# A change to a kernel

A Trainium2 kernel in raw Bass. Each change is traced through the code before it is run; then its result is given, and at the end why.

## The inputs

From the reference program:

~~~python
kernel_name = 'mk_flamingo_gated_d2_seqx_r8_b1e6e2'
~~~

The reference program's inputs, by name, type and shape:

~~~text
x: float32 [4, 256, 256]
ctx_512: float32 [4, 256, 64]
g_xattn: float32 [2]
g_ffn: float32 [2]
L0_xattn_Wq: float32 [64, 64]
L0_xattn_Wk: float32 [64, 64]
L0_xattn_gamma_raw: float32 []
L0_ffn_Wr: float32 [16, 256]
L0_ffn_br: float32 [16]
L0_ffn_W1: float32 [1024, 256]
L0_ffn_W2: float32 [256, 1024]
L1_xattn_Wq: float32 [2048, 256]
L1_xattn_w_kc_q: float32 [16, 128, 192]
L1_xattn_w_kc_kv: float32 [16, 128, 64]
L1_xattn_W_qr: float32 [16, 192, 64]
L1_xattn_W_kr: float32 [16, 64, 64]
L1_xattn_Wo: float32 [256, 2048]
L1_ffn_router_w: float32 [32, 256]
L1_ffn_e_bias: float32 [32]
L1_ffn_W_gate: float32 [32, 256, 128]
L1_ffn_W_up: float32 [32, 256, 128]
L1_ffn_W_down: float32 [32, 128, 256]
L1_ffn_shared_gate: float32 [256, 256]
L1_ffn_shared_up: float32 [256, 256]
L1_ffn_shared_down: float32 [256, 256]
~~~

## The kernel

This version passes the check below. Parts that the changes do not touch are left out, as marked.

~~~python
from contextlib import ExitStack
import concourse.bass as bass
import numpy as np
from concourse import mybir
F32 = mybir.dt.float32
F16 = mybir.dt.float16
ALU = mybir.AluOpType
ACT = mybir.ActivationFunctionType
AX = mybir.AxisListType
P = 128
B, S, D = 4, 256, 256
T = B * S
NT = T // P
# ... lines 14 to 21 left out
H, HK, DQ, R = 16, 128, 192, 64
HALF = DQ // 2
PAIRS = H // 2
# ... lines 25 to 36 left out
class Norm:
    def __init__(self, sem, name, size):
        self.size = size
        self.stats, self.aggr, self.var = sem(name + "_stats"), sem(name + "_aggr"), sem(name + "_var")
        self.std, self.rstd, self.xn = sem(name + "_std"), sem(name + "_rstd"), sem(name + "_xn")
def norm_stats(dve, g, nm, q):
# ... lines 43 to 49 left out
    dve.tensor_scalar(g.var[:, n * q:n * q + n], g.mv[:, n * q:n * q + n, 1], LN_EPS, None,
                      ALU.add).then_inc(nm.var, 1)
# ... lines 52 to 55 left out
def norm_inverse(dve, g, nm, q):
    n = nm.size
    dve.wait_ge(nm.std, q + 1)
    dve.reciprocal(g.rstd[:, n * q:n * q + n], g.std[:, n * q:n * q + n]).then_inc(nm.rstd, 1)
def norm_apply(eng, g, nm, q):
    n = nm.size
    eng.wait_ge(nm.rstd, q + 1)
    for t in range(n * q, n * q + n):
        eng.tensor_scalar(g.XN[:, t, :], g.X[:, t, :], g.mv[:, t, 0:1], g.rstd[:, t:t + 1],
                          ALU.subtract, ALU.mult).then_inc(nm.xn, 1)
# ... lines 66 to 72 left out
FOLDS = 6
FOLD_SPLIT = (0, 1, 5)
UP = 64.0
UPW = 256.0
UPP = 256.0
# ... lines 78 to 143 left out
def stage_first_layer(nc, g, i):
    with ExitStack() as ctx:
        sb = lambda name, shape, dt=F32: ctx.enter_context(nc.sbuf_tensor(name, shape, dt))
        sem = lambda name: ctx.enter_context(nc.semaphore(name))
# ... lines 148 to 183 left out
        d_x, d_ctx, d_wqk, d_raw, d_rope = map(sem, ["d_x", "d_ctx", "d_wqk", "d_raw", "d_rope"])
        d_w1, d_w2, d_wr, d_br, d_sh = map(sem, ["d_w1", "d_w2", "d_wr", "d_br", "d_sh"])
        id_zero, id_ok, kv_mul, kv_sum, kv_ok, kvp_ok, lg_fill = map(
            sem, ["id_zero", "id_ok", "kv_mul", "kv_sum", "kv_ok", "kvp_ok", "lg_fill"])
        filled, hi_ok, emptied, at_ps = map(sem, ["filled", "hi_ok", "emptied", "at_ps"])
        tanh_ok, gam_ok, max_ok, rep_ok, a_ok, xa_ok = map(
            sem, ["tanh_ok", "gam_ok", "max_ok", "rep_ok", "a_ok", "xa_ok"])
        sim_ok, mix_ok, split_ok, fold_a, fold_b = map(sem, ["sim_ok", "mix_ok", "split_ok", "fold_a", "fold_b"])
        (xt_ps, xt_ok, lg_ps, lg_ok, top_ok, mark_ok, mk_ok, h_ps, gelu_ok, mask_ps, ms_ok, ht_ok, y_ps, x2_ok,
         x2t_ps, xh_ok, xl_ok) = map(
            sem, ["xt_ps", "xt_ok", "lg_ps", "lg_ok", "top_ok", "mark_ok", "mk_ok", "h_ps", "gelu_ok", "mask_ps",
                  "ms_ok", "ht_ok", "y_ps", "x2_ok", "x2t_ps", "xh_ok", "xl_ok"])
        n0, n1, n2 = Norm(sem, "n0", NT), Norm(sem, "n1", 2), Norm(sem, "n2", 2)
# ... lines 197 to 211 left out
        with nc.Block() as block:
            @block.sync
            def _(sp):
# ... lines 215 to 235 left out
                for r in range(2, 4):
                    sp.wait_ge(filled, N_FOLD + FOLDS * (r - 1))
                    load_pair(sp, g, i, r, r % 2)
            @block.gpsimd
            def _(pool):
# ... lines 241 to 253 left out
                pool.tensor_tensor(lt(kc), lt(CT), tab(ck, 0, DC), ALU.mult).then_inc(kv_mul, 1)
                pool.tensor_tensor(lt(ks)[:, :, :, 0:q], lt(CT)[:, :, :, q:DC], tab(sk, 0, q),
                                   ALU.mult).then_inc(kv_mul, 1)
                pool.tensor_tensor(lt(ks)[:, :, :, q:DC], lt(CT)[:, :, :, 0:q], tab(sk, q, DC),
                                   ALU.mult).then_inc(kv_mul, 1)
                pool.wait_ge(kv_mul, 3)
                pool.tensor_tensor(g.KV[:, :, 0, :], kc[:, :, :], ks[:, :, :], ALU.add).then_inc(kv_sum, 1)
# ... lines 261 to 264 left out
                for t in range(NT):
                    pool.tensor_scalar(XA[:, t, :], g.X[:, t, :], mix[:, 1, t:t + 1], mix[:, 2, t:t + 1],
                                       ALU.mult, ALU.add).then_inc(xa_ok, 1)
                def masked(b, n):
# ... lines 269 to 273 left out
                    pool.tensor_tensor(HT[b % 2][:, 2 * n:2 * n + 2, :], GL[u % 2][:, :, :], MS[u % 2][:, :, :],
                                       ALU.mult).then_inc(ht_ok, 1)
                pool.wait_ge(kvp_ok, 1)
                pool.tensor_tensor(g.KVP[:, 1, :, :], g.KV[:, :, 0, :], g.KVP[:, 0, :, :],
                                   ALU.subtract).then_inc(kvp_ok, 1)
                def fold_second(k):
                    r, f = k // FOLDS, k % FOLDS
                    if f in FOLD_SPLIT:
# ... lines 282 to 285 left out
                        pool.tensor_tensor(lo, FS[:, 0:w], hi, ALU.subtract).then_inc(fold_b, 1)
# ... lines 287 to 292 left out
            def _(pe):
# ... lines 294 to 374 left out
                def fold(k):
                    r, f = k // FOLDS, k % FOLDS
                    wait_empty(pe, N_FOLD + k - (2 if f >= 4 else 4))
                    if f == 0:
                        pe.wait_ge(g.d_w[r], DW)
                    fold_product(pe, g, r, f, fold_bank(k)).then_inc(filled, 1)
                def mask(b, n):
# ... lines 382 to 384 left out
                    for o in range(2):
                        for j in range(2):
                            for c in range(2):
                                block_no = 2 * (2 * n + o) + c
                                pick = MK[:, 2 * b + j, block_no:block_no + 1].broadcast_to([P, BLK])
                                mm = pe.matmul(g.ps[BLK * c:BLK * c + BLK, MB, S * o + j * P:S * o + (j + 1) * P],
# ... lines 391 to 408 left out
                for k in range(FOLDS):
                    if k == FOLDS // 2:
                        symmetric(0)
                    fold(k)
                for b in range(B):
# ... lines 414 to 416 left out
                    if b == 0:
                        for k in range(FOLDS, 2 * FOLDS):
                            fold(k)
                    norm_turn(pe, g, n1, b, g.ps[:, TB, :]).then_inc(xt_ps, 1)
                    pe.wait_ge(xt_ok, b + 1)
                    if b == 0:
                        wait_empty(pe, N_FOLD + 2 * FOLDS - 1)
# ... lines 424 to 429 left out
                    for n in range(UNITS):
# ... lines 431 to 433 left out
                        for o in range(2):
                            for k in range(KT):
                                mm = pe.matmul(g.ps[:, HB + u % 2, S * o:S * o + S],
# ... lines 437 to 454 left out
            def _(act):
# ... lines 456 to 458 left out
                def context(h):
                    act.activation(CTT[:, 512 * h:512 * h + 512], bank(N_CTX[h])[0:DC, :],
                                   ACT.Copy).then_inc(emptied, 1)
                def projection(h):
                    act.activation(V[:, 512 * h:512 * h + 512], bank(N_V[h])[0:DC, :], ACT.Copy,
                                   scale=1.0 / 16.0).then_inc(emptied, 1)
                def similarity(b):
                    o = bank(N_SIM[b])
                    act.activation(SIM[:, 2 * b:2 * b + 2, :], o, ACT.Copy).then_inc(sim_ok, 1)
                    act.activation(SIG[:, 2 * b:2 * b + 2, :], o, ACT.Sigmoid).then_inc(emptied, 1)
                context(0)
                act.activation(GT[:, :], bank(N_G)[0:DC, 0:DC], ACT.Copy).then_inc(emptied, 1)
# ... lines 471 to 480 left out
                for k in range(KT):
                    for h in range(2):
                        act.activation(W1T[:, k, 512 * h:512 * h + 512], bank(N_W1 + 2 * k + h),
                                       ACT.Copy).then_inc(emptied, 1)
                for q in range(4):
                    act.activation(W2T[:, 2 * q:2 * q + 2, :], bank(N_W2 + q), ACT.Copy).then_inc(emptied, 1)
                o = bank(N_WR)
                act.activation(WrT[:, :, :], o[:, 0:KT * NBLK], ACT.Copy)
                act.activation(g.rwT[:, :, :], o[:, S:S + KT * E], ACT.Copy).then_inc(emptied, 1)
                for h in range(2):
                    act.activation(g.KH[:, 512 * h:512 * h + 512], bank(N_KV + h), ACT.Copy,
                                   scale=-1.0).then_inc(hi_ok, 1)
                for n in range(3):
                    act.activation(g.shT[:, n, :, :], bank(N_SH + n), ACT.Copy,
                                   scale=UPW if n == 2 else 1.0).then_inc(emptied, 1)
                def fold(k):
                    r, f = k // FOLDS, k % FOLDS
                    act.wait_ge(filled, N_FOLD + k + 1)
                    o = fold_bank(k)
                    if f in FOLD_SPLIT:
                        w = 2 * DQ if f < 2 else D
                        fold_keep(act, g, r, r, f, o).then_inc(fold_a, 1)
                        split_no = len(FOLD_SPLIT) * r + FOLD_SPLIT.index(f)
                        if split_no >= 1:
                            act.wait_ge(fold_b, split_no)
                        act.activation(FS[:, 0:w], o[:, 0:w], ACT.Copy, scale=UP).then_inc(emptied, 1)
                    else:
                        fold_keep(act, g, r, r, f, o).then_inc(emptied, 1)
# ... lines 509 to 516 left out
                def mask(b, n):
                    u = UNITS * b + n
                    act.wait_ge(mask_ps, u + 1)
                    act.activation(MS[u % 2][:, :, :], g.ps[:, MB, :], ACT.Copy).then_inc(ms_ok, 1)
                def second_norm(b):
                    act.wait_ge(x2t_ps, b + 1)
                    act.activation(g.XH[:, :, S * b:S * b + S], g.ps[:, UB, :].rearrange("p (k s) -> p k s", k=KT),
                                   ACT.Copy).then_inc(xh_ok, 1)
                for k in range(FOLDS):
                    fold(k)
                for b in range(B):
                    norm_root(act, g, n1, b)
                    if b == 0:
                        for k in range(FOLDS, 2 * FOLDS):
                            fold(k)
                    act.wait_ge(xt_ps, b + 1)
                    act.activation(XT[b % 2][:, :, :], g.ps[:, TB, :], ACT.Copy).then_inc(xt_ok, 1)
# ... lines 534 to 544 left out
            def _(dve):
                def first(b):
                    dve.wait_ge(at_ps, b + 1)
                    dve.wait_ge(xa_ok, 2 * b + 2)
                    for j in range(2):
                        t = 2 * b + j
                        dve.scalar_tensor_tensor(out=g.X[:, t, :], in0=g.ps[:, AB, S * j:S * j + S],
                                                 scalar=gam[:, 3:4], in1=XA[:, t, :], op0=ALU.mult,
                                                 op1=ALU.add).then_inc(g.x_done, 1)
                    dve.wait_ge(g.x_done, 2 * b + 2)
                    norm_stats(dve, g, n1, b)
                def route(b):
# ... lines 557 to 561 left out
                    dve.tensor_tensor(LG[:, t, FILL:], g.ps[:, AB, 0:2 * NBLK].rearrange("p (t n) -> p t n", t=2),
                                      br[:, :].unsqueeze(1).broadcast_to([P, 2, NBLK]), ALU.add).then_inc(lg_ok, 1)
# ... lines 564 to 573 left out
                def second(b):
                    dve.wait_ge(y_ps, b + 1)
                    for j in range(2):
                        t = 2 * b + j
                        dve.scalar_tensor_tensor(out=g.X[:, t, :], in0=g.ps[:, YB, D * j:D * j + D],
                                                 scalar=g.gate[:, 2:3], in1=g.X[:, t, :], op0=ALU.mult,
                                                 op1=ALU.add).then_inc(x2_ok, 1)
                    dve.wait_ge(x2_ok, 2 * b + 2)
                    norm_stats(dve, g, n2, b)
                def rest(b):
                    dve.wait_ge(xh_ok, b + 1)
                    dve.tensor_tensor(g.XL[:, :, S * b:S * b + S], g.ps[:, UB, :].rearrange("p (k s) -> p k s", k=KT),
                                      g.XH[:, :, S * b:S * b + S], ALU.subtract).then_inc(xl_ok, 1)
                def kv_rest():
                    for h in range(2):
                        dve.wait_ge(hi_ok, h + 1)
                        dve.scalar_tensor_tensor(out=g.KL[:, 512 * h:512 * h + 512], in0=g.ps[:, (N_KV + h) % 4, :],
                                                 scalar=-1.0, in1=g.KH[:, 512 * h:512 * h + 512], op0=ALU.mult,
                                                 op1=ALU.subtract).then_inc(split_ok, 1)
                def mixture():
                    dve.wait_ge(tanh_ok, 2)
                    dve.tensor_scalar(gam[:, 1:2], gam[:, 0:1], -1.0, 1.0, ALU.mult, ALU.add).then_inc(gam_ok, 1)
                    dve.tensor_scalar(gam[:, 3:4], gam[:, 0:1], g.gate[:, 0:1], 0.5, ALU.mult,
                                      ALU.mult).then_inc(gam_ok, 1)
                    norm_inverse(dve, g, n0, 0)
                    dve.wait_ge(gam_ok, 2)
                    dve.tensor_scalar(gam[:, 2:3], gam[:, 1:2], g.gate[:, 0:1], None, ALU.mult).then_inc(gam_ok, 1)
                    dve.wait_ge(gam_ok, 3)
                    dve.wait_ge(n0.rstd, 1)
                    dve.tensor_scalar(mix[:, 0, :], g.rstd[:, :], gam[:, 2:3], None, ALU.mult).then_inc(mix_ok, 1)
                    dve.wait_ge(mix_ok, 1)
                    dve.tensor_scalar(mix[:, 1, :], mix[:, 0, :], 1.0, None, ALU.add).then_inc(mix_ok, 1)
                    dve.tensor_tensor(mix[:, 2, :], g.mv[:, :, 0], mix[:, 0, :], ALU.mult).then_inc(mix_ok, 1)
                    dve.wait_ge(mix_ok, 3)
                    dve.tensor_scalar(mix[:, 2, :], mix[:, 2, :], -1.0, None, ALU.mult).then_inc(mix_ok, 1)
                dve.wait_ge(d_x, 32)
                norm_stats(dve, g, n0, 0)
                for b in range(B):
# ... lines 612 to 642 left out
                    for j in range(2):
# ... lines 644 to 647 left out
                        dve.scalar_tensor_tensor(out=A[:, t, :], in0=SIM[:, t, :],
                                                 scalar=m8[:, j, ROUNDS - 1, last:last + 1],
                                                 in1=SIG[:, t, :], op0=ALU.is_ge, op1=ALU.mult).then_inc(a_ok, 1)
                first(B - 1)
                norm_inverse(dve, g, n1, B - 1)
                norm_apply(dve, g, n1, B - 1)
                rest(B - 3)
                second(B - 2)
                route(B - 1)
                norm_inverse(dve, g, n2, B - 2)
                norm_apply(dve, g, n2, B - 2)
                rest(B - 2)
                second(B - 1)
                norm_inverse(dve, g, n2, B - 1)
                norm_apply(dve, g, n2, B - 1)
                rest(B - 1)
def stage_latent_attention(nc, g, i):
    with ExitStack() as ctx:
        sb = lambda name, shape, dt=F32: ctx.enter_context(nc.sbuf_tensor(name, shape, dt))
        sem = lambda name: ctx.enter_context(nc.semaphore(name))
        two = lambda name, shape: [sb(f"{name}{u}", shape) for u in range(2)]
        two16 = lambda name, shape: [sb(f"{name}{u}", shape, F16) for u in range(2)]
        TM = two("TM", [HALF, 4, 512])
        RO = sb("RO", [HALF, 2, 2, 2, 512])
        Q = [two16(f"Q{h}", [P, T]) for h in range(2)]
        HI = [slice(0, DC), slice(DC, P)]
# ... lines 674 to 694 stand in the diff
        def pairs(eng, step, cross):
            for t in HEAD:
                step(0, 0, t, True, False)
            with eng.Fori(0, (PAIRS - 2) // 2, 1) as it:
                for u in range(2):
                    for t in TILES:
                        step(it * 2 + u, u, t, True, True)
                    for t in HEAD:
                        cross(it * 2 + (u + 1), 1 - u, t, True, True)
            for t in TILES:
                step(PAIRS - 2, 0, t, True, False)
            for t in HEAD:
                cross(PAIRS - 1, 1, t, False, False)
            for t in TILES:
                step(PAIRS - 1, 1, t, False, False)
        with nc.Block() as block:
            @block.sync
            def _(sp):
                with sp.Fori(0, PAIRS // 2 - 2, 1) as it:
                    for u in range(2):
                        r = it * 2 + (4 + u)
                        sp.wait_ge(fold_ps, it * 12 + (DONE + 6 * (u + 1)))
                        load_pair(sp, g, i, r, u)
            @block.tensor
            def _(pe):
                def fold(r, u, f):
                    pe.wait_ge(fold_ok, 6 * r + (f + FOLD0))
                    if f == 0:
                        pe.wait_ge(g.d_w[u], (r + (2 - u)) * (DW // 2))
                    fold_product(pe, g, u, f, g.ps[:, FO, :]).then_inc(fold_ps, 1)
                def queries(q, u, t):
                    n, h, a = t // 4, t // 2 % 2, t % 2
                    pe.wait_ge(rope_ok, 8 * q + (t - 1 + ROPE0))
                    pe.wait_ge(fold_ok, 6 * q + (2 + FOLD0))
# ... lines 729 to 731 left out
                                           cx[:, k, h * DQ + a * HALF:h * DQ + (a + 1) * HALF],
                                           xx[:, k, 512 * n:512 * n + 512], start=(k == 0 and m == 0),
                                           stop=(k == KT - 1 and m == 2))
                    mm.then_inc(q_ps, 1)
                def to_context(q, u, n):
                    pe.wait_ge(sum_ok, 8 * q + (4 * n + 4 + SUM0))
                    pe.wait_ge(fold_ok, 6 * q + (5 + FOLD0))
                    pe.wait_ge(qc_ok, 2 * q + (n + QC0))
                    for a in range(2):
                        for h in range(2):
                            mm = pe.matmul(g.ps[DC * h:DC * h + DC, QP, :], g.M[u][:, 2 * h + a, :],
                                           RO[:, n, h, a, :], start=(a == 0), stop=(a == 1))
                    mm.then_inc(qc_ps, 1)
                def scores(p, u, t):
                    pe.wait_ge(qc_ok, 2 * p + (t // 4 + 1 + QC0))
                    pe.wait_ge(exp_ok, 8 * p + (t - 1 + EXP0))
                    for h in range(2):
                        for m, kx in enumerate((g.KH, g.KL)):
                            mm = pe.matmul(g.ps[:, SC + t % 2, S * h:S * h + S], Q[h][u][:, t * P:(t + 1) * P],
                                           kx[:, S * (t // 2):S * (t // 2) + S], start=(m == 0), stop=(m == 1))
# ... lines 752 to 758 stand in the diff
                            mm = pe.transpose(o[:, (4 * part + j) * P:(4 * part + j + 1) * P],
                                              PHL[t % 2][:, part, j // 2, (j % 2) * P:(j % 2 + 1) * P],
# ... lines 761 to 773 stand in the diff
                    output_share(pe, g, t // 2, range(0, 4) if t % 2 == 0 else range(4, PAIRS - 1))
                def step(p, u, t, asks, folds):
                    scores(p, u, t)
                    if asks:
                        queries(p + 1, 1 - u, t)
                    else:
                        shares(t)
                    if t == 1:
                        to_context(p, u, 1)
                    if t == AHEAD and asks:
                        to_context(p + 1, 1 - u, 0)
                    if folds and t >= 3:
                        fold(p + 2, u, t - 3)
                    if t in (3, 5, 7):
                        attend(p, t // 2 - 1)
                    if t >= 1:
                        turn(p, t - 1)
                def cross(p, u, t, asks, folds):
                    scores(p, u, t)
                    if asks:
                        queries(p + 1, 1 - u, t)
                    else:
                        if t == 0:
                            pe.wait_ge(rope_ok, 8 * PAIRS + ROPE0)
                            pe.wait_ge(cx_ok, 4 * p - 2 + CXOK0)
                        shares(t)
                    if t == 0:
                        if folds:
                            fold(p + 1, 1 - u, FOLDS - 1)
                        turn(p - 1, LAST)
                    else:
                        to_context(p, u, 1)
                        attend(p - 1, B - 1)
                        turn(p, 0)
                pe.wait_ge(credit, 1)
                for t in range(NT):
                    queries(0, 0, t)
                    if t == FIRST:
                        to_context(0, 0, 0)
                pairs(pe, step, cross)
                turn(PAIRS - 1, LAST)
                attend(PAIRS - 1, B - 1)
            @block.scalar
            def _(act):
                def fold(r, u, f):
                    act.wait_ge(fold_ps, 6 * r + (f + 1))
                    fold_keep(act, g, r, u, f, g.ps[:, FO, :]).then_inc(fold_hi if f in FOLD_SPLIT else fold_ok, 1)
                def to_context(q, u, n):
                    act.wait_ge(qc_ps, 2 * q + (n + 1 + QCPS0))
                    for h in range(2):
                        act.activation(Q[h][u][HI[h], 512 * n:512 * n + 512], g.ps[HI[h], QP, :],
# ... lines 825 to 841 stand in the diff
                    act.activation(g.XCH[:, bass.ds(p, 1), S * b:S * b + S], g.ps[:, CXB, 0:S],
                                   ACT.Copy, scale=1.0 / UPP).then_inc(cx_hi, 1)
                def step(p, u, t, asks, folds):
                    softmax(p, t)
                    if t == 1:
                        to_context(p, u, 1)
                    if t == AHEAD and asks:
                        to_context(p + 1, 1 - u, 0)
                    if folds and t >= 3:
# ... lines 851 to 856 stand in the diff
                    softmax(p, t)
# ... lines 858 to 867 stand in the diff
                pairs(act, step, cross)
                turned(PAIRS - 1, LAST)
                attended(PAIRS - 1, B - 1)
            @block.gpsimd
            def _(pool):
# ... lines 873 to 898 stand in the diff
                def rotate(q, t):
                    st, a = t // 2, t % 2
                    dve.wait_ge(q_ps, 8 * q + (t + 1))
                    dve.wait_ge(sum_ok, 8 * q + (2 * st - 2 + SUM0))
                    batches = lambda x: x.rearrange("p (b s) -> p b s", b=2)
                    over = lambda x: x.unsqueeze(1).broadcast_to([HALF, 2, S])
                    src = batches(g.ps[0:HALF, QA + a, :])
                    c, s = (0, 1) if a == 0 else (3, 2)
                    dve.tensor_tensor(batches(TM[st % 2][:, c, :]), src, over(g.cosq[:, a, :]), ALU.mult)
                    dve.tensor_tensor(batches(TM[st % 2][:, s, :]), src, over(g.sinq[:, 1 - a, :]),
                                      ALU.mult).then_inc(rope_ok, 1)
                def fold(r, u, f):
                    if f in FOLD_SPLIT:
                        dve.wait_ge(fold_hi, 3 * r + (FOLD_SPLIT.index(f) + 1))
                        fold_rest(dve, g, r, u, f, g.ps[:, FO, :]).then_inc(fold_ok, 1)
                def to_context(q, u, n):
                    cols = slice(512 * n, 512 * n + 512)
                    dve.wait_ge(qc_hi, 4 * q + (2 * n + 2))
                    for h in range(2):
                        m = dve.tensor_tensor(Q[h][u][HI[1 - h], cols], g.ps[HI[h], QP, :], Q[h][u][HI[h], cols],
                                              ALU.subtract)
                    m.then_inc(qc_ok, 1)
                def attended(p, b):
                    dve.wait_ge(cx_hi, 4 * p + (b + 1))
                    cols = slice(S * b, S * b + S)
                    dve.scalar_tensor_tensor(out=g.XCL[:, bass.ds(p, 1), cols], in0=g.ps[:, CXB, 0:S],
                                             scalar=1.0 / UPP, in1=g.XCH[:, bass.ds(p, 1), cols], op0=ALU.mult,
                                             op1=ALU.subtract).then_inc(cx_ok, 1)
                def lowest(p, t):
                    dve.wait_ge(s_ps, 8 * p + (t + 1))
                    dve.tensor_reduce(low[:, t % 2, :], g.ps[:, SC + t % 2, :].rearrange("p (h s) -> p h s", h=2),
# ... lines 930 to 974 stand in the diff
                for t in range(NT):
                    rotate(0, t)
# ... lines 977 to 984 stand in the diff
        sb = lambda name, shape, dt=F32: ctx.enter_context(nc.sbuf_tensor(name, shape, dt))
        sem = lambda name: ctx.enter_context(nc.semaphore(name))
        RING = 5
        GF, EF = 8 - TOP_G, 8 - TOP_E
        EP = ST_T * EPT
        eb = sb("eb", [P, E])
        EG = [sb(f"EG{n}", [P, EPT, KT, EI]) for n in range(RING)]
        EU = [sb(f"EU{n}", [P, EPT, KT, EI]) for n in range(RING)]
        ED = [sb(f"ED{n}", [P, EPT, D]) for n in range(RING)]
        XP = sb("XP", [P, 2, NT, D], F16)
        SG = sb("SG", [P, NT, E])
        SBI = sb("SBI", [P, NT, E])
        hl = sb("hl", [P, 2, NT * GROUPS, 2])
        tp = sb("tp", [P, 4, NT * GROUPS])
        GB = sb("GB", [P, NT, GF + GROUPS])
        GR = sb("GR", [P, NT, GF + GROUPS])
        g8 = sb("g8", [P, NT, 8])
        gm = sb("gm", [P, NT, GROUPS])
        mz = sb("mz", [P, NT, E])
        MB = sb("MB", [P, NT, EF + E])
# ... lines 1005 to 1007 left out
        MKb = sb("MKb", [P, NT, E], F16)
# ... lines 1009 to 1014 left out
        WP = sb("WP", [P, NT, 2, EP], F16)
# ... lines 1016 to 1018 left out
        tri = sb("tri", [P, P], F16)
        ones = sb("ones", [P, P], F16)
        own = sb("own", [P, EPT])
        SM = sb("SM", [P, NT, E * CAP], F16)
        STT = g.wide[:, :, :].rearrange("p a n -> p (a n)").bitcast(F16)[:, 0:ST_T * T].rearrange(
# ... lines 1024 to 1031 left out
        YP = sb("YP", [P, ST_T, 2, D], F16)
        count = lambda n: min(EPT, E - EPT * n)
        d_eb, stored, out_ps, gate_ok, xt_ps, xt = map(sem, ["d_eb", "stored", "out_ps", "gate_ok", "xt_ps3", "xt3"])
        n3 = Norm(sem, "n3", 2)
        d_e = [sem(f"d_e{n}") for n in range(RING)]
        (c_fill, iota_ok, iotf_ok, tri0, tri_ok, own_ok, rl_ps, sg_ok, gu_sh, sl_ok, hs_ok) = map(
            sem, ["c_fill", "iota_ok", "iotf_ok", "tri0", "tri_ok", "own_ok", "rl_ps",
                  "sg_ok", "gu_sh", "sl_ok", "hs_ok"])
        (rt, mk_ok, w_ok, wp_a, wp_b, cnt_ps, place_ok, s_ok, xp_a, xp_b, xg_ps, xg_act, xg_dve, ws_ps,
         ws_ok) = map(
            sem, ["rt", "mk_ok2", "w_ok", "wp_a", "wp_b", "cnt_ps", "place_ok", "s_ok", "xp_a", "xp_b",
                  "xg_ps", "xg_act", "xg_dve", "ws_ps", "ws_ok"])
        (gu_ps, se_ok, hp_ok, st_ps, st_ok, y_ps, yh_ok, yl_ok, acc_ps, fin_ok, hp0) = map(
            sem, ["gu_ps", "se_ok", "hp_ok", "st_ps", "st_ok", "y_ps2", "yh_ok", "yl_ok",
# ... lines 1046 to 1053 left out
        with nc.Block() as block:
# ... lines 1055 to 1088 left out
            def _(pe):
                def output(t):
                    if t >= 4:
                        pe.wait_ge(g.x_done, NT + t - 3)
                    output_share(pe, g, t, range(PAIRS - 1 if t < 4 else 0, PAIRS)).then_inc(out_ps, 1)
# ... lines 1094 to 1133 left out
                for t in range(NT):
                    pe.wait_ge(s_ok, t + 1)
                    for (k, c), bank in zip(gathers, GBANK):
                        a, z = chunks[c]
                        for part in range(2):
                            mm = pe.matmul(g.ps[:, bank, 0:z - a], XP[:, part, t, k * P:(k + 1) * P],
                                           SM[:, t, a:z], start=(t == 0 and part == 0),
                                           stop=(t == NT - 1 and part == 1))
# ... lines 1142 to 1164 left out
                def turn(n):
# ... lines 1166 to 1168 left out
                    o = g.ps[0:m, STB + n % 2, :].bitcast(F16)
# ... lines 1170 to 1203 left out
                def scatter(t, n):
                    m = CAP * count(n)
                    for part in range(2):
                        mm = pe.matmul(acc(t), STT[0:m, n, t * P:(t + 1) * P], YP[0:m, n, part, :], start=False,
                                       stop=(n == ST_T - 1 and part == 1), skip_group_check=True)
# ... lines 1209 to 1219 left out
            def _(act):
                def turned_norm(q):
                    act.wait_ge(xt_ps, q + 1)
                    act.activation(g.XT[:, :, S * q:S * q + S],
                                   g.ps[:, 4 + q % 2, :].rearrange("p (k s) -> p k s", k=KT),
                                   ACT.Copy).then_inc(xt, 1)
                    act.wait_ge(n3.xn, 2 * q + 2)
                    act.activation(XP[:, 0, 2 * q:2 * q + 2, :], g.XN[:, 2 * q:2 * q + 2, :], ACT.Copy,
                                   scale=UP).then_inc(xp_a, 1)
# ... lines 1229 to 1245 left out
                act.activation(WP[:, :, 0, 0:E], W[:, :, :], ACT.Copy, scale=UPW).then_inc(wp_a, 1)
                act.wait_ge(xg_ps, 1)
                for n, ((k, c), bank) in enumerate(zip(gathers, GBANK)):
                    if n % 2 == 0:
                        a, z = chunks[c]
                        act.activation(XG[:, k, a:z], g.ps[:, bank, 0:z - a], ACT.Copy,
                                       scale=1.0 / UP).then_inc(xg_act, 1)
                def results(n):
# ... lines 1254 to 1257 left out
                    act.activation(YP[0:m, n, 0, :], g.ps[0:m, Y + n % 2, 0:D], ACT.Copy,
                                   scale=wslot[0:m, n:n + 1]).then_inc(yh_ok, 1)
                def turned(n):
                    m = CAP * count(n)
                    act.wait_ge(st_ps, n + 1)
                    act.wait_ge(st_ok, n)
                    act.activation(STT[0:m, n, :], g.ps[0:m, STB, :].bitcast(F16), ACT.Copy).then_inc(st_ok, 1)
                turned(0)
                for n in range(ST_T):
# ... lines 1267 to 1273 left out
                    if n % 2 == 0 and n + 2 < ST_T:
                        turned(n + 2)
                results(ST_T - 1)
            @block.vector
            def _(dve):
# ... lines 1279 to 1285 left out
                dve.tensor_reduce(own[:, :], id3, AX.X, ALU.add).then_inc(own_ok, 1)
                link(dve.tensor_scalar(fin_gate[:, :], g.gate[:, 3:4], 1.0 / UPW, None, ALU.mult))
                link(dve.tensor_scalar(out_gate[:, :], g.gate[:, 1:2], 1.0 / UP, None, ALU.mult))
                def second_part(q):
                    t = slice(2 * q, 2 * q + 2)
                    dve.wait_ge(xp_a, q + 1)
                    dve.scalar_tensor_tensor(out=XP[:, 1, t, :], in0=g.XN[:, t, :], scalar=UP, in1=XP[:, 0, t, :],
                                             op0=ALU.mult, op1=ALU.subtract).then_inc(xp_b, 1)
                for t in range(NT):
                    dve.wait_ge(out_ps, t + 1)
                    dve.scalar_tensor_tensor(out=g.X[:, t, :], in0=g.ps[:, OUT_BANKS[t % 4], 0:D], scalar=out_gate[:, 0:1],
                                             in1=g.X[:, t, :], op0=ALU.mult, op1=ALU.add).then_inc(g.x_done, 1)
# ... lines 1298 to 1304 left out
                def shared(n):
                    h, o = shared_steps[n]
                    dve.wait_ge(sl_ok, n + 1)
                    dve.tensor_tensor(HS[:, o, 512 * h:512 * h + 512], SL[n % 2][:, :],
                                      g.ps[:, 2 * (n % 2) + 1, :], ALU.mult).then_inc(hs_ok, 1)
# ... lines 1310 to 1366 left out
                dve.tensor_scalar(W[:, :, :], WR_[:, :, :], ROUTE_SCALE, None, ALU.mult).then_inc(w_ok, 1)
                shared(3)
                dve.wait_ge(cnt_ps, 1)
                dve.scalar_tensor_tensor(out=place[:, :, :],
                                         in0=g.ps[:, 5, 0:NT * E].rearrange("p (t e) -> p t e", t=NT),
                                         scalar=1.0, in1=MK[:, :, :], op0=ALU.add,
                                         op1=ALU.mult).then_inc(place_ok, 1)
                dve.wait_ge(w_ok, 1)
                dve.wait_ge(wp_a, 1)
                dve.scalar_tensor_tensor(out=WP[:, :, 1, 0:E], in0=W[:, :, :], scalar=UPW, in1=WP[:, :, 0, 0:E],
                                         op0=ALU.mult, op1=ALU.subtract).then_inc(wp_b, 1)
# ... lines 1378 to 1385 left out
                for n, ((k, c), bank) in enumerate(zip(gathers, GBANK)):
                    if n % 2 == 1:
                        a, z = chunks[c]
                        dve.tensor_scalar(XG[:, k, a:z], g.ps[:, bank, 0:z - a], 1.0 / UP, None,
                                          ALU.mult).then_inc(xg_dve, 1)
# ... lines 1391 to 1394 left out
                dve.tensor_reduce(wslot[0:SLOTS, :], ws[0:SLOTS].rearrange("p n a j -> p n (a j)"), AX.X,
                                  ALU.add).then_inc(ws_ok, 1)
                def second(n):
                    m = CAP * count(n)
                    dve.wait_ge(yh_ok, n + 1)
                    dve.scalar_tensor_tensor(out=YP[0:m, n, 1, :], in0=g.ps[0:m, Y + n % 2, 0:D],
                                             scalar=wslot[0:m, n:n + 1], in1=YP[0:m, n, 0, :], op0=ALU.mult,
                                             op1=ALU.subtract).then_inc(yl_ok, 1)
                def turned(n):
                    m = CAP * count(n)
                    dve.wait_ge(st_ps, n + 1)
                    dve.wait_ge(st_ok, n)
                    dve.tensor_copy(STT[0:m, n, :], g.ps[0:m, STB + 1, :].bitcast(F16)).then_inc(st_ok, 1)
                turned(1)
                dve.wait_ge(hp0, 2)
                for n in range(ST_T):
# ... lines 1411 to 1415 left out
                    dve.tensor_tensor(HP[n % 2][:, 0:c, 0:CAP],
                                      SE[n % 2][:, 0:m].rearrange("p (j w) -> p j w", j=c),
                                      g.ps[:, GU + n % 2, SLOTS:SLOTS + m].rearrange("p (j w) -> p j w", j=c),
                                      ALU.mult).then_inc(hp_ok, 1)
# ... lines 1420 to 1424 left out
                for b in range(B):
                    dve.wait_ge(acc_ps, 2 * b + 2)
                    for t in (2 * b, 2 * b + 1):
                        dve.scalar_tensor_tensor(out=g.X[:, t, :], in0=g.ps[:, ACC + b, D * (t % 2):D * (t % 2) + D],
                                                 scalar=fin_gate[:, 0:1], in1=g.X[:, t, :], op0=ALU.mult,
                                                 op1=ALU.add).then_inc(fin_ok, 1)
def store_x(nc, g, out):
    with nc.semaphore("stored") as stored, nc.Block() as block:
# ... lines 1433 to 1436 left out
def build(nc, i, out, stages=4):
    g = Shared()
    with ExitStack() as ctx:
        sb = lambda name, shape, dt=F32: ctx.enter_context(nc.sbuf_tensor(name, shape, dt))
        sem = lambda name: ctx.enter_context(nc.semaphore(name))
        g.ps = ctx.enter_context(nc.psum_tensor("ps", [P, 8, 512], F32))
# ... lines 1443 to 1455 left out
        g.d_ropeq = sem("d_ropeq")
        g.x_done = sem("x_done")
        with ExitStack() as middle:
            mb = lambda name, shape, dt=F32: middle.enter_context(nc.sbuf_tensor(name, shape, dt))
# ... lines 1460 to 1464 left out
            two = lambda name, shape, dt=F32: [mb(f"{name}{u}", shape, dt) for u in range(2)]
# ... lines 1466 to 1471 left out
            g.d_w = [sem("d_w_even"), sem("d_w_odd")]
# ... lines 1473 to 1483 left out
def rope_tables():
    def table(width):
        inv = (1.0 / 10000.0 ** (np.arange(0, width, 2, dtype=np.float32) / np.float32(width))).astype(np.float32)
# ... lines 1487 to 1507 left out
~~~

## The check

Each version is built for the chip and then run in the instruction-level simulator with its race detector on. The run must end, and the outputs must be finite and agree with the reference within bounds. A version can fail by a data race, a semaphore race, a deadlock, NaN or inf, wrong values, a read of memory that it has not written, or a refusal by the build. The simulator fills memory that was never written with NaN and refuses most reads of bytes that still belong to an earlier tile. The race detector takes semaphore waits and drains, with what follows from them, as order. Queue order serves between TensorE's matmuls and transposes, except in the row-tile case below; on another engine it does not order a compute instruction's write after an earlier compute instruction's read, whatever the distance. It also counts as data races, when nothing orders them, two engines on one PSUM bank and 32-partition quadrant, reads included; two matmuls from different row tiles of one tiling mode into one bank and quadrant; and two Pool instructions in which different Q7 cores both read or both write the same 16 partitions, the cores being counted from each operand's start partition. A wait on an engine's compute instruction covers its earlier compute instructions. Most reads of SBUF or PSUM bytes last written under another tensor's name are refused, padding included.

## Change 1, to the kernel above

~~~diff
--- before.py
+++ after.py
@@ -674,21 +674,23 @@
         low = sb("low", [P, 2, 2])
         PB = two("PB", [P, 2, S])
         tot = sb("tot", [P, 2, 2])
-        low_tot = sb("low_tot", [P, 2, 2])
+        part_tot = sb("part_tot", [P, 2, 2])
         inv = sb("inv", [P, 2, 2])
+        PBN = two("PBN", [P, 2, S])
         PHL = two16("PHL", [P, 2, 2, S])
-        PTS = two16("PTS", [P, 8, 2 * P])
+        PTS = two16("PTS", [P, 2, 4, 2 * P])
         FIRST, AHEAD = 5, 6
         QA, QP, SC, PTB, CXB, FO = 0, 2, 3, 5, 6, 7
         (q_ps, rope_ok, sum_ok, qc_ps, qc_ok, s_ps, low_ok, exp_ok, inv_ok, norm_ok, t_ps, t_ok, cx_ps, cx_ok,
-         fold_ps, fold_ok, credit, fold_hi, qc_hi, cx_hi, tot_ok, rem_ok) = map(sem, [
+         fold_ps, fold_ok, credit, fold_hi, qc_hi, cx_hi, tot_ok, hi_ok, rem_ok, tl_ok) = map(sem, [
              "q_ps", "rope_ok", "sum_ok", "qc_ps", "qc_ok", "s_ps", "low_ok", "exp_ok", "inv_ok", "norm_ok",
              "t_ps", "t_ok", "cx_ps", "cx_ok", "fold_ps", "fold_ok", "credit", "fold_hi", "qc_hi",
-             "cx_hi", "tot_ok", "rem_ok"])
-        EXP0, ROPE0, TPS0, TOK0, CXPS0, CXOK0, QC0, QCPS0, SUM0, FOLD0, REM0 = 2, 2, 2, 1, 2, 1, 1, 2, 4, 1, 2
+             "cx_hi", "tot_ok", "p_hi", "rem_ok", "tl_ok"])
+        EXP0, ROPE0, TPS0, TOK0, CXPS0, CXOK0, QC0, QCPS0, SUM0, FOLD0, NORM0, REM0 = 2, 2, 2, 1, 2, 1, 1, 2, 4, 1, 2, 2
         DONE, NSPLIT = 2 * FOLDS, len(FOLD_SPLIT)
         starts = [(exp_ok, EXP0), (rope_ok, ROPE0), (t_ps, TPS0), (t_ok, TOK0), (cx_ps, CXPS0), (cx_ok, CXOK0),
-                  (qc_ok, QC0), (qc_ps, QCPS0), (sum_ok, SUM0), (rem_ok, REM0),
+                  (qc_ok, QC0), (qc_ps, QCPS0), (sum_ok, SUM0), (norm_ok, NORM0), (tl_ok, TOK0),
+                  (rem_ok, REM0),
                   (fold_ok, DONE + FOLD0), (fold_ps, DONE), (fold_hi, 2 * NSPLIT)]
         HEAD, TILES = range(0, 2), range(2, NT)
         LAST = NT - 1
@@ -752,7 +754,7 @@
                     mm.then_inc(s_ps, 1)
                 def turn(p, t):
                     pe.wait_ge(rem_ok, 8 * p + (t + 1 + REM0))
-                    pe.wait_ge(t_ok, 8 * p + (t + TOK0))
+                    pe.wait_ge(tl_ok, 8 * p + (t + TOK0))
                     o = g.ps[:, PTB, :].bitcast(F16)
                     for part in range(2):
                         for j in range(4):
@@ -761,13 +763,13 @@
                                               g.ident16[:, :])
                     mm.then_inc(t_ps, 1)
                 def attend(p, b):
-                    pe.wait_ge(t_ok, 8 * p + (2 * b + 2 + TOK0))
+                    pe.wait_ge(tl_ok, 8 * p + (2 * b + 2 + TOK0))
                     pe.wait_ge(cx_ok, 4 * p + (b + CXOK0))
                     for j in range(2):
                         for m, (kv, part) in enumerate(((0, 0), (0, 1), (1, 0))):
                             for h in range(2):
                                 mm = pe.matmul(g.ps[DC * h:DC * h + DC, CXB, 0:S], g.KVP[:, kv, 2 * b + j, :],
-                                               PTS[b % 2][:, 4 * part + 2 * h + j, :], start=(j == 0 and m == 0),
+                                               PTS[b % 2][:, part, 2 * h + j, :], start=(j == 0 and m == 0),
                                                stop=(j == 1 and m == 2))
                     mm.then_inc(cx_ps, 1)
                 def shares(t):
@@ -825,17 +827,24 @@
                                        ACT.Copy).then_inc(qc_hi, 1)
                 def softmax(p, t):
                     act.wait_ge(low_ok, 8 * p + (t + 1))
-                    act.wait_ge(rem_ok, 8 * p + (t - 1 + REM0))
+                    act.wait_ge(norm_ok, 8 * p + (t - 1 + NORM0))
                     for h in range(2):
                         e = act.activation(PB[t % 2][:, h, :], g.ps[:, SC + t % 2, h * S:(h + 1) * S], ACT.Exp,
                                            bias=low[:, t % 2, h:h + 1], scale=-1.0,
                                            accum_out=tot[:, t % 2, h:h + 1])
                     e.then_inc(exp_ok, 1)
+                def rounded(p, t):
+                    act.wait_ge(inv_ok, 8 * p + (t + 1))
+                    act.wait_ge(t_ps, 8 * p + (t - 1 + TPS0))
+                    for h in range(2):
+                        e = act.activation(PHL[t % 2][:, 0, h, :], PB[t % 2][:, h, :], ACT.Copy,
+                                           scale=inv[:, t % 2, h:h + 1])
+                    e.then_inc(hi_ok, 1)
                 def turned(p, t):
                     act.wait_ge(t_ps, 8 * p + (t + 1 + TPS0))
                     act.wait_ge(cx_ps, 4 * p + (t // 2 - 1 + CXPS0))
-                    act.activation(PTS[t // 2 % 2][:, :, (t % 2) * P:(t % 2 + 1) * P],
-                                   g.ps[:, PTB, :].bitcast(F16).rearrange("p (j n) -> p j n", j=8),
+                    act.activation(PTS[t // 2 % 2][:, 0, :, (t % 2) * P:(t % 2 + 1) * P],
+                                   g.ps[:, PTB, :].bitcast(F16)[:, 0:512].rearrange("p (j n) -> p j n", j=4),
                                    ACT.Copy).then_inc(t_ok, 1)
                 def attended(p, b):
                     act.wait_ge(cx_ps, 4 * p + (b + 1 + CXPS0))
@@ -851,6 +860,7 @@
                         fold(p + 2, u, t - 3)
                     if t in (3, 5, 7):
                         attended(p, t // 2 - 1)
+                    rounded(p, t)
                     if t >= 1:
                         turned(p, t - 1)
                 def cross(p, u, t, asks, folds):
@@ -858,10 +868,12 @@
                     if t == 0:
                         if folds:
                             fold(p + 1, 1 - u, FOLDS - 1)
+                        rounded(p, 0)
                         turned(p - 1, LAST)
                     else:
                         to_context(p, u, 1)
                         attended(p - 1, B - 1)
+                        rounded(p, 1)
                         turned(p, 0)
                 act.wait_ge(credit, 1)
                 to_context(0, 0, 0)
@@ -873,26 +885,43 @@
                 for s, v in starts:
                     pool.sem_inc(s, v)
                 pool.sem_inc(credit, 2)
-                def rotated(q, st):
+                def rotated(q, st, a):
                     n, h, tm = st // 2, st % 2, TM[st % 2]
-                    pool.wait_ge(rope_ok, 8 * q + (2 * st + 2 + ROPE0))
-                    pool.wait_ge(qc_ps, 2 * q + (n + QCPS0 - 1))
-                    pool.tensor_tensor(RO[:, n, h, 0, :], tm[:, 0, :], tm[:, 2, :], ALU.subtract).then_inc(sum_ok, 1)
-                    pool.tensor_tensor(RO[:, n, h, 1, :], tm[:, 3, :], tm[:, 1, :], ALU.add).then_inc(sum_ok, 1)
+                    if a == 0:
+                        pool.wait_ge(rope_ok, 8 * q + (2 * st + 2 + ROPE0))
+                        pool.wait_ge(qc_ps, 2 * q + (n + QCPS0 - 1))
+                        pool.tensor_tensor(RO[:, n, h, 0, :], tm[:, 0, :], tm[:, 2, :],
+                                           ALU.subtract).then_inc(sum_ok, 1)
+                    else:
+                        pool.tensor_tensor(RO[:, n, h, 1, :], tm[:, 3, :], tm[:, 1, :], ALU.add).then_inc(sum_ok, 1)
                 def normalise(p, t):
                     pool.wait_ge(inv_ok, 8 * p + (t + 1))
-                    pool.wait_ge(t_ps, 8 * p + (t - 1 + TPS0))
-                    pool.tensor_tensor(PHL[t % 2][:, 0, :, :], PB[t % 2][:, :, :],
+                    pool.wait_ge(rem_ok, 8 * p + (t - 1 + REM0))
+                    pool.tensor_tensor(PBN[t % 2][:, :, :], PB[t % 2][:, :, :],
                                        inv[:, t % 2, :].unsqueeze(2).broadcast_to([P, 2, S]),
                                        ALU.mult).then_inc(norm_ok, 1)
+                def remainder(p, t):
+                    pool.wait_ge(norm_ok, 8 * p + (t + 1 + NORM0))
+                    pool.wait_ge(hi_ok, 8 * p + (t + 1))
+                    pool.tensor_tensor(PHL[t % 2][:, 1, :, :], PBN[t % 2][:, :, :], PHL[t % 2][:, 0, :, :],
+                                       ALU.subtract).then_inc(rem_ok, 1)
                 def step(p, u, t, asks, folds):
                     normalise(p, t)
-                    if asks and t % 2 == 1:
-                        rotated(p + 1, t // 2)
+                    remainder(p, t)
+                    if t % 2 == 0 and t > 0 and asks:
+                        rotated(p + 1, t // 2 - 1, 1)
+                    if t % 2 == 1 and asks:
+                        rotated(p + 1, t // 2, 0)
                 def cross(p, u, t, asks, folds):
-                    step(p, u, t, asks, folds)
+                    normalise(p, t)
+                    remainder(p, t)
+                    if t == 0:
+                        rotated(p, 3, 1)
+                    elif asks:
+                        rotated(p + 1, 0, 0)
                 for st in range(4):
-                    rotated(0, st)
+                    for a in range(2):
+                        rotated(0, st, a)
                 pairs(pool, step, cross)
             @block.vector
             def _(dve):
@@ -930,45 +959,41 @@
                                       AX.X, ALU.min).then_inc(low_ok, 1)
                 def inverse(p, t):
                     dve.wait_ge(exp_ok, 8 * p + (t + 1 + EXP0))
-                    dve.tensor_scalar(low_tot[:, t % 2, :], tot[:, t % 2, :], 1.0 / UPP, None,
+                    dve.tensor_scalar(part_tot[:, t % 2, :], tot[:, t % 2, :], 1.0 / UPP, None,
                                       ALU.mult).then_inc(tot_ok, 1)
                     dve.wait_ge(tot_ok, 8 * p + (t + 1))
-                    dve.reciprocal(inv[:, t % 2, :], low_tot[:, t % 2, :]).then_inc(inv_ok, 1)
-                def remainder(p, t):
-                    dve.wait_ge(norm_ok, 8 * p + (t + 1))
-                    for h in range(2):
-                        m = dve.scalar_tensor_tensor(out=PHL[t % 2][:, 1, h, :], in0=PB[t % 2][:, h, :],
-                                                     scalar=inv[:, t % 2, h:h + 1], in1=PHL[t % 2][:, 0, h, :],
-                                                     op0=ALU.mult, op1=ALU.subtract)
-                    m.then_inc(rem_ok, 1)
+                    dve.reciprocal(inv[:, t % 2, :], part_tot[:, t % 2, :]).then_inc(inv_ok, 1)
+                def turned(p, t):
+                    dve.wait_ge(t_ok, 8 * p + (t + 1 + TOK0))
+                    dve.tensor_copy(PTS[t // 2 % 2][:, 1, :, (t % 2) * P:(t % 2 + 1) * P],
+                                    g.ps[:, PTB, :].bitcast(F16)[:, 512:1024].rearrange("p (j n) -> p j n", j=4)
+                                    ).then_inc(tl_ok, 1)
                 def step(p, u, t, asks, folds):
                     lowest(p, t)
+                    if t >= 2:
+                        turned(p, t - 2)
+                    inverse(p, t)
+                    if asks:
+                        rotate(p + 1, t)
                     if t == 2:
                         to_context(p, u, 1)
                     if t == LAST and asks:
                         to_context(p + 1, 1 - u, 0)
                     if folds and t in (4, 5):
                         fold(p + 2, u, t - 4)
-                    if asks:
-                        rotate(p + 1, t)
                     if t in (4, 6):
                         attended(p, t // 2 - 2)
-                    if t >= 1:
-                        remainder(p, t - 1)
-                    inverse(p, t)
                 def cross(p, u, t, asks, folds):
                     lowest(p, t)
+                    turned(p - 1, NT - 2 + t)
+                    inverse(p, t)
                     if asks:
                         rotate(p + 1, t)
                     if t == 0:
                         attended(p - 1, B - 2)
-                        remainder(p - 1, LAST)
+                        if folds:
+                            fold(p + 1, 1 - u, FOLDS - 1)
                     else:
-                        remainder(p, 0)
-                    inverse(p, t)
-                    if t == 0 and folds:
-                        fold(p + 1, 1 - u, FOLDS - 1)
-                    if t == 1:
                         attended(p - 1, B - 1)
                 dve.wait_ge(credit, 1)
                 dve.wait_ge(g.d_ropeq, 32)
@@ -977,8 +1002,9 @@
                     if t == FIRST + 1:
                         to_context(0, 0, 0)
                 pairs(dve, step, cross)
-                remainder(PAIRS - 1, LAST)
                 attended(PAIRS - 1, B - 2)
+                for t in (NT - 2, LAST):
+                    turned(PAIRS - 1, t)
                 attended(PAIRS - 1, B - 1)
 def stage_moe(nc, g, i, out):
     with ExitStack() as ctx:
~~~

### Trace

1. Hunks in order.
- Allocation: `low_tot` becomes `part_tot`; new `PBN` (fp32, 2×2 KiB); `PTS` reshaped to [P,2,4,256]; new semaphores `p_hi` (`hi_ok`) and `tl_ok`; new credits `norm_ok`=2, `tl_ok`=1.
- PE `turn`, `attend`: wait on `tl_ok` instead of `t_ok`; new `PTS` index.
- ACT: `softmax` waits `norm_ok` instead of `rem_ok`; new `rounded` writes `PHL` part 0; `turned` copies the first half of bank PTB; calls added.
- Pool: `rotated` split by `a`; `normalise` writes `PBN`; `remainder` moves here; new step and cross.
- DVE: new `turned` copies the second half of PTB; step and cross reordered; tail changed.

Let g = 8p+t. Raw counts exclude the start credits.

2. Bank PTB, three engines. DVE `turned(g)` waits `t_ok` ≥ g+2, raw g+1, so ACT's read of tile g is complete. PE `turn(g)` waits `tl_ok` ≥ g+1, raw g, so DVE's read of g−1 is complete, and ACT's through it. At g=0 the credit serves. The bank passes PE, ACT, DVE in strict turn. Columns 512:1024 hold part 1 by `(4 * part + j) * P`, matching `PTS[...][:, 1]`.

3. `PTS`. `attend(p,b)` waits `tl_ok` raw 8p+2b+2, covering both halves of tiles 2b and 2b+1. DVE's overwrite follows `t_ok`, which follows ACT's `cx_ps` wait, raw 4p+t//2−1: the attend two batches back, the last reader of that slot.

4. `PB`, `tot`, `inv`: what did the dropped `rem_ok` wait guard? `softmax(g)` now waits `norm_ok` raw g−1, so `normalise(g−2)` and `inverse(g−2)` are done. The new reader `rounded(g−2)` of `PB` and `inv` is on ACT itself, where queue order does not cover a write after a read.
- t≥1: `turned(g−2)` stands before `softmax(g)` and waits `t_ps` raw g−1. `turn(g−2)` waited `rem_ok` raw g−1, and `remainder(g−2)` waited `hi_ok` ≥ g−1.
- t=0: step(7) issues `turned(p−1,6)`, which is g−2. t=1: cross(0) issues `turned(p−1,7)`. For p=0, g=2 has `turned(0,0)` from step(1).
- `inverse(g)` rewrites `inv` after `exp_ok` of g and inherits the chain.

The hazard is closed by `act.wait_ge(t_ps, ...)` in `turned`.

5. `PHL`, `PBN`. `rounded(g)` waits `t_ps` raw g−1, so PE has read slot g−2 and Pool's `remainder(g−2)` is behind it. `remainder(g)` waits `hi_ok` ≥ g+1 and `norm_ok` raw g+1, which orders both inputs and carries the `t_ps` wait. `normalise(g)` waits `rem_ok` raw g−1 before rewriting `PBN`. All Pool operands start at partition 0 in SBUF. The fp16 ACT output goes to SBUF, and part 1 is still product minus rounded part. `part_tot` is written before the `tot_ok` wait.

6. Count of `rotated` calls, each adding 1 to `sum_ok`.
- Prologue: st 0..3, both `a`, 8 increments for q=0.
- step p=0: t=1,3,5,7 give (1,st,0) for st 0..3; t=2,4,6 give (1,st,1) for st 0..2.
- cross(1,0) gives `rotated(1,3,1)`, the eighth; cross(1,1) gives (2,0,0).
- Last: cross(7,0) gives (7,3,1); `asks` is false afterwards.

The total stays 8 per q, in the order (st,0),(st,1). The `a == 1` half has no wait instruction but follows the `rope_ok` and `qc_ps` waits of its `a == 0` half on the Pool queue. It writes `RO[..., 1, :]`, disjoint from the first half.

7. Do the delayed halves block their waiters? PE `to_context(q,n)` needs raw 8q+4n+4.
- n=0, at step(p,6), needs (p+1,1,1), issued at Pool step(p,4): earlier.
- n=1, at cross(p,1), needs (p,3,1) at Pool cross(p,0), after `remainder(p,0)`. That needs `rounded(p,0)`, preceded on ACT by `softmax(p,0)` and `fold`, all fed by PE cross(0), which comes earlier.
- DVE `rotate(q,t)` needs raw 8q+2st−2, both halves of st−2. `rotate(p+1,4)` needs (0,1) from Pool step(p,2). `rotate(p+1,0)` needs (p,2,1) from Pool step(p−1,6). `rotate(p+1,2)` needs (p,3,1) from cross(p,0). Each is earlier, and `TM` is protected since the count includes the second half.

8. Cycle search with the new DVE order. Per step, PE: scores(t), queries(t), to_context, fold, attend, turn(t−1). ACT: softmax(t), to_context, fold, attended, rounded(t), turned(t−1). DVE: lowest(t), turned(t−2), inverse(t), rotate(t), to_context, fold, attended.
- `turn(t−1)` needs DVE `turned(t−2)` in DVE step t, after `lowest(t)`, which needs scores(t), earlier on PE. It needs ACT `turned(t−2)` from ACT step t−1, fed by PE step t−1.
- `attend(p,0)` at PE step 3 needs DVE `turned(1)` in DVE step 3: same dependencies. It needs `cx_ok` raw 4p, `attended(p−1,3)` in DVE cross(1).
- That needs ACT `attended(p−1,3)` in ACT cross(1), fed by `attend(p−1,3)` in PE cross(1), which needs `tl_ok` raw 8p. DVE `turned(p−1,7)` stands ahead of it in DVE cross(1), and ACT `turned(p−1,7)` is in ACT cross(0). `cx_ok` raw 4p−1 comes from DVE cross(0).
- ACT step t holds `rounded(t)` after to_context, fold and attended, which need PE step t's items before `turn(t−1)`. PE `to_context(p+1,0)` at t=6 needs `fold_ok` raw 6q+5, which for q≥2 includes fold f=4 of step 7 in pair q−2, and `qc_ok` from DVE step 2. PE `fold` f=1 at step 4 needs DVE fold 0 in DVE step 4, after `inverse(4)` and `rotate(4)`. `inverse(4)` needs `softmax(4)`, first in ACT step 4; `rotate(4)` needs queries(4), ahead of the fold on PE.
- fold f=2 at PE step 5 needs DVE fold 1 in step 5, alike. Fold 5 in cross(0): PE needs ACT's fold 4 from step 7; DVE's part follows `attended(p−1,2)`, fed by ACT step 7.
- scores(p,4) needs `qc_ok` raw 2p+2 from DVE step 2; scores(p+1,0) needs DVE step 7's to_context, fed by ACT step 6. DVE step 7 itself needs only scores(7), queries(7) and ACT step 6 and 7 heads.

No wait points forward into a cycle.

9. First and last trips. For p=0, DVE steps 0 and 1 skip `turned`; PE `turn(0,0)` passes on the credit, and `turn(0,1)` in step 2 meets DVE `turned(0,0)` in step 2. At the tail PE `turn(7,6)` needs DVE `turned(7,5)` in step 7. `turn(7,7)` needs `tl_ok` raw 63, DVE `turned(7,6)` in the tail, behind `attended(7,2)`, fed by `attend(7,2)` and ACT in step 7. `attend(7,3)` needs raw 64 from `turned(7,7)`, ahead of the final `attended`. DVE issues 64 `turned` calls, each once and in order.

10. Semaphores and space. Apart from the start credits, `tl_ok`, `hi_ok`, `norm_ok` and `rem_ok` each have one incrementing engine. The new credits precede `credit`; PE and ACT wait on it at entry, and Pool's own `rem_ok` and `norm_ok` waits follow its increments. `exp_ok` still guards the score banks, unchanged by `rounded`, which reads only SBUF. Two semaphores and 4 KiB per partition are added; the other allocations are left out, so no total can be formed.

11. Weighing. No printed line yields a race, cycle or changed value. The riskiest access is `softmax` rewriting `PB` after ACT's own `rounded` read, closed through `act.wait_ge(t_ps, 8 * p + (t + 1 + TPS0))` in `turned`. The open item is SBUF room for `PBN`. The forecast is a pass.

Verdict before the run: it passes the check (chance of passing: 77 in 100).

### Result

The version passed the check.

## Why change 1 passed

A near version failed with a data race:

~~~text
PsumBankConflict: PSUM bank conflict (core 0): DVE READ(ps) and the earlier Activation READ(ps) both use PSUM bank 5, partitions 0-31, and nothing orders them: the earlier instruction is Activation instruction #112 and engine DVE is only synchronized with Activation instructions through #107.
Prior Instruction I-3100 : ACT Activation wait:S[cx_ps]>=1 out=[dt.float16@PTS0_set:[[2048, 128], [256, 4], [1, 128]]] in=[dt.float16@ps_set+5120:[[8192, 128], [1, 512]], 0, 1, 0] func=ActivationFunctionType.Copy  update:S[t_ok]++1
[cut]
~~~

From that version to this one:

~~~diff
--- before.py
+++ after.py
@@ -755,5 +755,4 @@
                 def turn(p, t):
                     pe.wait_ge(rem_ok, 8 * p + (t + 1 + REM0))
-                    pe.wait_ge(t_ok, 8 * p + (t + TOK0))
                     pe.wait_ge(tl_ok, 8 * p + (t + TOK0))
                     o = g.ps[:, PTB, :].bitcast(F16)
@@ -765,5 +764,4 @@
                     mm.then_inc(t_ps, 1)
                 def attend(p, b):
-                    pe.wait_ge(t_ok, 8 * p + (2 * b + 2 + TOK0))
                     pe.wait_ge(tl_ok, 8 * p + (2 * b + 2 + TOK0))
                     pe.wait_ge(cx_ok, 4 * p + (b + CXOK0))
@@ -967,6 +965,5 @@
                     dve.reciprocal(inv[:, t % 2, :], part_tot[:, t % 2, :]).then_inc(inv_ok, 1)
                 def turned(p, t):
-                    dve.wait_ge(t_ps, 8 * p + (t + 1 + TPS0))
-                    dve.wait_ge(cx_ps, 4 * p + (t // 2 - 1 + CXPS0))
+                    dve.wait_ge(t_ok, 8 * p + (t + 1 + TOK0))
                     dve.tensor_copy(PTS[t // 2 % 2][:, 1, :, (t % 2) * P:(t % 2 + 1) * P],
                                     g.ps[:, PTB, :].bitcast(F16)[:, 512:1024].rearrange("p (j n) -> p j n", j=4)
~~~

The exposed place is bank `PTB` = 5. The change splits its evacuation: ACT's `turned` copies fp16 columns 0:512 and DVE's new `turned` copies 512:1024. The message counts two engines on one bank and quadrant as a conflict, reads included. The Trainium skill's page "PSUM — Partial Sum Buffer" states the same for trn2: a ScalarE read against a VectorE read collides even at disjoint columns, and colliding readers mostly get wrong data.

The line that keeps it right is `dve.wait_ge(t_ok, 8 * p + (t + 1 + TOK0))`. At p=0, t=0 it asks for 2: the credit of 1 plus the increment on ACT's copy of tile 0.

The near version waited on `t_ps` and `cx_ps` there, both incremented by PE, so both copies were released by the same transposes with nothing between them. Its message names bank 5 and the earlier I-3100, which writes `PTS0_set` and updates `t_ok`; `cx_ps>=1` fits p=0, t//2=0. The DVE instruction is cut; `turned` holds DVE's only read of bank 5 in the printed lines of this stage.

The dropped waits stay covered: ACT's copy waits on the same `t_ps` and `cx_ps` values before incrementing `t_ok`, and `tl_ok` follows `t_ok`, so PE needs only `tl_ok`.

The trace in hindsight. Step 2 decided it: it named the `t_ok` wait in DVE's `turned` and the order PE, ACT, DVE on `PTB`, the line the near version lacked. Steps 3 and 4 closed the `PTS` and `PB` rewrites through inherited waits. Step 8 has two slips, neither of which changes its result. The `fold_ok` wait of `to_context` is 6q+6 against a credit of `DONE + FOLD0` = 13, so the raw count is 6q−7; the figure 6q+5 includes the 12 credited folds, and the fold it names, f=4 of step 7 in pair q−2, is right. DVE step 7 needs more than the trace lists: its `turned(p, 5)` waits on ACT's `turned(p, 5)`, the last item of ACT step 6, and `rotate` waits on `sum_ok` from Pool step 4. The pass settles the open item of steps 10 and 11: `PBN` and the two added semaphores fit.

To carry over. When the evacuation of one PSUM bank is split between ScalarE and VectorE, check that the second engine waits on the first engine's copy, not only on the TensorE producer; disjoint columns of one bank and quadrant do not separate them.
